# A change to a kernel

A Trainium2 kernel in raw Bass. Each change is traced through the code before it is run; then its result is given, and at the end why.

## The inputs

From the reference program:

~~~python
kernel_name = 'mk_perceiver_d4_seqx_r4_002b12'
~~~

The reference program's inputs, by name, type and shape:

~~~text
x: float32 [8, 64, 256]
ctx_1024: float32 [8, 1601, 256]
fside_SxS2_0: float32 [64, 1601]
mask_Bx1xSxS2_bk0: bool [8, 1, 64, 1601]
mask_BxS2_bk0: bool [8, 1601]
L0_xattn_W_pts: float32 [256, 16]
L0_xattn_b_pts: float32 [16]
L0_xattn_W_w: float32 [256, 16]
L0_xattn_b_w: float32 [16]
L0_xattn_W_k: float32 [256, 256]
L0_xattn_b_k: float32 [256]
L0_xattn_W_v: float32 [256, 256]
L0_xattn_b_v: float32 [256]
L0_xattn_W_o: float32 [256, 256]
L0_xattn_b_o: float32 [256]
L0_attn_w_qkv: float32 [768, 256]
L0_attn_b_qkv: float32 [768]
L0_attn_w_out: float32 [256, 256]
L0_attn_b_out: float32 [256]
L0_ffn_Wr: float32 [256, 8]
L0_ffn_br: float32 [8]
L0_ffn_W_up: float32 [4, 256, 682]
L0_ffn_b_up: float32 [4, 682]
L0_ffn_W_down: float32 [8, 682, 256]
L0_ffn_b_down: float32 [8, 256]
L1_xattn_W_q: float32 [256, 256]
L1_xattn_W_k: float32 [256, 256]
L1_xattn_W_v: float32 [256, 256]
L1_xattn_W_proj: float32 [256, 256]
L1_xattn_b_proj: float32 [256]
L1_attn_ln0_g: float32 [256]
L1_attn_ln0_b: float32 [256]
L1_attn_pre_g: float32 [256]
L1_attn_pre_b: float32 [256]
L1_attn_post_g: float32 [256]
L1_attn_post_b: float32 [256]
L1_attn_tm_decay: float32 [1024]
L1_attn_tm_first: float32 [1024]
L1_attn_tm_mix_k: float32 [256]
L1_attn_tm_mix_v: float32 [256]
L1_attn_tm_mix_r: float32 [256]
L1_attn_tm_Wk: float32 [256, 1024]
L1_attn_tm_Wv: float32 [256, 1024]
L1_attn_tm_Wr: float32 [256, 1024]
L1_attn_tm_Wo: float32 [1024, 256]
L1_attn_cm_mix_k: float32 [256]
L1_attn_cm_mix_r: float32 [256]
L1_attn_cm_Wk: float32 [256, 1024]
L1_attn_cm_Wv: float32 [1024, 256]
L1_attn_cm_Wr: float32 [256, 256]
L1_ffn_w_freq_real: float32 [256, 256]
L1_ffn_w_freq_imag: float32 [256, 256]
L1_ffn_bias: float32 [256]
L2_xattn_g1: float32 [256]
L2_xattn_b1: float32 [256]
L2_xattn_g2: float32 [256]
L2_xattn_b2: float32 [256]
L2_xattn_Wq: float32 [256, 1024]
L2_xattn_Wkv: float32 [256, 2048]
L2_xattn_Wout: float32 [1024, 256]
L2_attn_rkv_w: float32 [1536, 256]
L2_attn_out_w: float32 [256, 512]
L2_attn_time_decay: float32 [256]
L2_attn_time_first: float32 [256]
L2_attn_time_decay_rev: float32 [256]
L2_attn_time_first_rev: float32 [256]
L2_ffn_router_w: float32 [8, 256]
L2_ffn_expert_gate: float32 [8, 256, 512]
L2_ffn_expert_up: float32 [8, 256, 512]
L2_ffn_expert_down: float32 [8, 512, 256]
L2_ffn_shared_gate: float32 [256, 512]
L2_ffn_shared_up: float32 [256, 512]
L2_ffn_shared_down: float32 [512, 256]
L3_xattn_Wq: float32 [256, 256]
L3_xattn_bq: float32 [256]
L3_xattn_Wk: float32 [256, 256]
L3_xattn_Wv: float32 [256, 256]
L3_xattn_Wo: float32 [256, 256]
L3_xattn_bo: float32 [256]
L3_xattn_scale_mul_log: float32 [1, 16, 1, 1]
L3_attn_Wq: float32 [256, 1024]
L3_attn_Wk: float32 [256, 256]
L3_attn_Wv: float32 [256, 256]
L3_attn_Wo: float32 [1024, 256]
L3_ffn_gate_w: float32 [32, 256]
L3_ffn_gate_bias: float32 [32]
L3_ffn_w_gate: float32 [32, 128, 256]
L3_ffn_w_up: float32 [32, 128, 256]
L3_ffn_w_down: float32 [32, 256, 128]
L3_ffn_sh_gate: float32 [256, 256]
L3_ffn_sh_up: float32 [256, 256]
L3_ffn_sh_down: float32 [256, 256]
~~~

## The kernel

This version passes the check below. Parts that the changes do not touch are left out, as marked.

~~~python
from contextlib import ExitStack
import concourse.bass as bass
from concourse import mybir
F32 = mybir.dt.float32
F16 = mybir.dt.float16
I32 = mybir.dt.int32
U32 = mybir.dt.uint32
U8 = mybir.dt.uint8
BF16 = mybir.dt.bfloat16
ALU = mybir.AluOpType
ACT = mybir.ActivationFunctionType
AX = mybir.AxisListType
P = 128
B, S, D = 8, 64, 256
# ... lines 15 to 17 left out
NK = 1601
# ... lines 19 to 25 left out
        self.sem, self.n, self.loop = sem, 0, None
# ... lines 27 to 41 left out
        self.sem, self.at = sem, {n: i + 1 for i, n in enumerate(names)}
# ... lines 43 to 72 left out
    def sem(self, name):
        sem = self.nc.alloc_semaphore(name)
        self.sems.setdefault(name.split("_")[0], []).append(sem)
        return sem
# ... lines 77 to 95 left out
    def run(self, nc, link, dst, src, part=P, steps=("moments", "inverse", "scaling"), paced=None):
# ... lines 97 to 176 left out
def layer_0_xattn(k):
# ... lines 178 to 185 left out
    sem = lambda n: k.sem("l0x_" + n)
# ... lines 187 to 195 left out
    with ExitStack() as c:
# ... lines 197 to 239 left out
        with nc.Block() as block:
# ... lines 241 to 353 left out
            def _(act):
# ... lines 355 to 372 left out
                def weigh(t):
                    act.wait_ge(scored, t + 1)
                    nc.scalar.activation(att[:], below[:], ACT.Exp, scale=float(D) ** -0.5).then_inc(att_exp, 1)
                high(0)
                for n in range(NT * PAIRS):
# ... lines 378 to 392 left out
                    if t > 0 and m == 0:
                        weigh(t - 1)
                weigh(NT - 1)
# ... lines 396 to 398 left out
            def _(dve):
# ... lines 400 to 426 left out
                link(v.reciprocal(wsum[:], wsum[:]))
# ... lines 428 to 442 left out
                def score(n):
                    t, m = divmod(n, PAIRS)
                    dve.wait_ge(k_made, n + 1)
                    v.tensor_tensor(prod[:, n % 2, :, :], two(PS[:, K_BANK + n % 2, :]),
                                    qk[:, t, :].unsqueeze(1).to_broadcast([P, 2, D]), ALU.mult).then_inc(k_used, 1)
                    dve.wait_ge(k_used, n + 1)
                    link(v.tensor_reduce(energy[:, t % 2, 2 * m:2 * m + 2, :],
                                         prod[:, n % 2, :, :].rearrange("p x (h d) -> p x h d", h=H), AX.X, ALU.add))
# ... lines 451 to 458 left out
                def shares(t):
                    dve.wait_ge(att_exp, t + 1)
                    link(v.tensor_reduce(emax[:], att[:].rearrange("p n h -> p h n"), AX.X, ALU.add))
                    link(v.reciprocal(emax[:], emax[:]))
                    link(v.tensor_tensor(att[:], att[:], emax[:].unsqueeze(1).to_broadcast([P, NP, H]), ALU.mult))
                def weigh(t, part):
                    dve.wait_ge(v_copied, (t + 1) * PAIRS)
                    at = slice(part * QUARTER, (part + 1) * QUARTER)
                    mine = heads(val[:, t % SLOTS, at, :])
                    return v.tensor_tensor(mine, mine, att[:, at, :].rearrange("p n h -> p (n h)").unsqueeze(2).to_broadcast(
                        [P, QUARTER * H, DH]), ALU.mult)
                def even(t):
                    link(weigh(t, 2))
# ... lines 472 to 488 left out
                def tail(t, m):
                    if m == 1:
                        shares(t)
                    elif m == 2:
                        link(weigh(t, 1))
                    elif m == 3:
                        weigh(t, 3).then_inc(odd_weighed, 1)
                        dve.wait_ge(odd_weighed, t + 1)
                    elif m == 4:
                        link(weigh(t, 0))
# ... lines 499 to 505 left out
                for n in range(NT * PAIRS):
# ... lines 507 to 509 left out
                    score(n)
# ... lines 511 to 550 left out
def layer_0_attn(k):
    nc, PS, w = k.nc, k.PS, k.l0a_weights
    DH = D // H
    R = H // 2
# ... lines 555 to 562 left out
    sem = lambda n: k.sem("l0a_" + n)
# ... lines 564 to 569 left out
    logs, ratio, angle, distance, score = sem("logs"), sem("ratio"), sem("angle"), sem("distance"), sem("score")
# ... lines 571 to 573 left out
    with ExitStack() as c:
# ... lines 575 to 607 left out
        with nc.Block() as block:
# ... lines 609 to 623 left out
            def _(pe):
# ... lines 625 to 708 left out
                pe.wait_ge(score, 1)
# ... lines 710 to 747 left out
            def _(act):
# ... lines 749 to 799 left out
                for p0, p1 in UNITS:
                    nc.scalar.activation(few(a, p0, p1), few(g, p0, p1), ACT.Exp, scale=-3.2).then_inc(score, 1)
# ... lines 802 to 807 left out
            def _(dve):
# ... lines 809 to 900 left out
                for u, (p0, p1) in enumerate(UNITS):
                    dve.wait_ge(score, u + 1)
                    at = slice(2 * p0, 2 * p1)
                    n = 2 * (p1 - p0) * R
                    inv = nc_inv[:, at, :].rearrange("p b r -> p (b r)")
                    link(v.tensor_reduce(inv, few(a, p0, p1).rearrange("p (n s) -> p n s", s=S), AX.X, ALU.add))
                    link(v.reciprocal(inv, inv))
# ... lines 908 to 910 left out
                    link(v.tensor_tensor(out[:, :, :, DH], inv.unsqueeze(2).to_broadcast([P, n, 2]),
# ... lines 912 to 916 left out
                for u, (t0, t1) in enumerate(UNITS):
# ... lines 918 to 923 left out
                    link(v.reciprocal(low_d, low_d))
# ... lines 925 to 932 left out
def layer_0_ffn(k):
    nc, PS, ins = k.nc, k.PS, k.ins
    E, F, G = 8, 682, 4
    TOP = TOK // E
    FC = (F + P - 1) // P
    FULL = (FC - 1) * P
# ... lines 939 to 954 left out
    with ExitStack() as c:
# ... lines 956 to 981 left out
        with nc.Block() as block:
            @block.sync
            def _(sp):
# ... lines 985 to 991 left out
                for g in range(G):
                    sp.dma_start(w_up[:, g, :, :], ins["L0_ffn_W_up"][g].rearrange("(c p) n -> p c n", p=P)).then_inc(up_loaded[g], 16)
                    for e in range(2 * g, 2 * g + 2):
                        wd = ins["L0_ffn_W_down"][e]
                        sp.dma_start(w_down[:, e, 0:FC - 1, :],
                                     wd[0:FULL, :].rearrange("(f p) n -> p f n", p=P)).then_inc(down_loaded[g], 16)
                        sp.dma_start(w_down[0:width[-1], e, FC - 1, :], wd[FULL:F, :]).then_inc(down_loaded[g], 16)
# ... lines 999 to 1120 left out
            def _(dve):
# ... lines 1122 to 1132 left out
                link(v.reciprocal(zs[:], zs[:]))
# ... lines 1134 to 1249 left out
        self.scale = sb("scale", [P, 1])
# ... lines 1251 to 1266 left out
        link = self.k.pool_link.on(pool)
# ... lines 1268 to 1343 left out
def layer_2_ffn(k):
    nc, PS, ins = k.nc, k.PS, k.ins
    E, FF = 8, 512
    PER = FF // P
    st = Stages(k.sem("l2f_stage"), ["xn", "xn_psum", "xn_t", "xn_low", "logits", "top", "score", "scaled", "scaled_psum",
# ... lines 1349 to 1351 left out
    with ExitStack() as c:
# ... lines 1353 to 1360 left out
        score = k.sb(c, "l2f_score", [P, NT])
# ... lines 1362 to 1368 left out
        with nc.Block() as block:
# ... lines 1370 to 1374 left out
            def _(pool):
# ... lines 1376 to 1380 left out
                st.end(nc.gpsimd.tensor_copy(where_f[:], where[:, :, 0]), "score")
# ... lines 1382 to 1409 left out
            def _(act):
# ... lines 1411 to 1415 left out
                st.wait(act, "score")
                link = k.act_link.on(act)
                link(nc.scalar.activation(score[:], best[:, :, 0], ACT.Sigmoid))
                for t in range(NT):
                    last = nc.scalar.activation(xn[:, t, :], xn[:, t, :], ACT.Copy, scale=score[:, t:t + 1])
# ... lines 1421 to 1435 left out
            def _(dve):
# ... lines 1437 to 1452 left out
                st.wait(dve, "score")
# ... lines 1454 to 1463 left out
def layer_3_ffn(k):
    nc, PS, ins = k.nc, k.PS, k.ins
    E, G, TOP_G, SCALE = 32, 8, 4, 2.5
    PER = E // G
# ... lines 1468 to 1470 left out
    with ExitStack() as c:
# ... lines 1472 to 1477 left out
        sc = k.sb(c, "l3f_sc", [P, NT, G, PER])
# ... lines 1479 to 1482 left out
        before = k.sb(c, "l3f_before", [P, G, G])
# ... lines 1484 to 1494 left out
        with nc.Block() as block:
# ... lines 1496 to 1544 left out
            def _(dve):
# ... lines 1546 to 1555 left out
                flat = sc[:].rearrange("p t g n -> p t (g n)")
                link(v.tensor_tensor(flat, scores[:], b_r[:].unsqueeze(1).to_broadcast([P, NT, E]), ALU.add))
                v.tensor_tensor(hi[:], sc[:, :, :, 0:2], sc[:, :, :, 2:4], ALU.max)
                link(v.tensor_tensor(lo[:], sc[:, :, :, 0:2], sc[:, :, :, 2:4], ALU.min))
# ... lines 1560 to 1580 left out
                link(v.tensor_tensor(sc[:].rearrange(in_group), sc[:].rearrange(in_group),
# ... lines 1582 to 1592 left out
                link(v.reciprocal(wsum[:], wsum[:]))
# ... lines 1594 to 1602 left out
def layer_1_attn(k):
# ... lines 1604 to 1607 left out
    sem = lambda n: k.sem("l1a_" + n)
# ... lines 1609 to 1619 left out
    with ExitStack() as c:
# ... lines 1621 to 1664 left out
        with nc.Block() as block:
# ... lines 1666 to 1808 left out
            def _(dve):
# ... lines 1810 to 1841 left out
                def invert(j):
                    dve.wait_ge(den_made, j + 1)
                    v.reciprocal(den[:, j % 2, :], den[:, j % 2, :]).then_inc(inverted, 1)
# ... lines 1845 to 1906 left out
        before = k.sb(c, "l2a_before", [P, TOK])
# ... lines 1908 to 2032 left out
        nc, link = self.k.nc, self.k.pool_link.on(pool)
# ... lines 2034 to 2038 left out
def layer_3_attn(k):
    nc, PS, ins, w = k.nc, k.PS, k.ins, k.l3a_weights
    DH, KVH = 64, 4
    R = H // 2
# ... lines 2043 to 2048 left out
    sem = lambda n: k.sem("l3a_" + n)
# ... lines 2050 to 2057 left out
    with ExitStack() as c:
# ... lines 2059 to 2076 left out
        rsum = sb("rsum", [P, B, R])
# ... lines 2078 to 2082 left out
        with nc.Block() as block:
# ... lines 2084 to 2257 left out
            def _(dve):
# ... lines 2259 to 2277 left out
                def weigh(b):
                    dve.wait_ge(exped, b + 1)
                    link(v.tensor_reduce(rsum[:, b, :], rows(p[:, b, :]), AX.X, ALU.add))
                    link(v.tensor_scalar(rsum[:, b, :], rsum[:, b, :], TINY, None, ALU.max))
                    link(v.reciprocal(rsum[:, b, :], rsum[:, b, :]))
                    v.tensor_tensor(rows(p[:, b, :]), rows(p[:, b, :]), rsum[:, b, :].unsqueeze(2).to_broadcast([P, R, S]),
                                    ALU.mult).then_inc(weighted, 1)
# ... lines 2285 to 2300 left out
                weigh(0)
# ... lines 2302 to 2304 left out
                weigh(1)
                query(1, 3)
                for b in range(2, B):
                    shift(b)
                    weigh(b)
# ... lines 2310 to 2321 left out
def context_attention(k, name, normed, finished, later=None):
    nc, PS, ins = k.nc, k.PS, k.ins
    DH = D // H
    R = H // 2
# ... lines 2326 to 2395 left out
    turned_made, biased, exp_done, summed, raw_copied = (k.sem(f"{name}_{s}") for s in (
        "turned_made", "biased", "exp_done", "summed", "raw_copied"))
# ... lines 2398 to 2404 left out
    with ExitStack() as c_:
# ... lines 2406 to 2474 left out
        with nc.Block() as block:
# ... lines 2476 to 2532 left out
            def _(pool):
# ... lines 2534 to 2551 left out
                def make_bias(b):
                    pool.wait_ge(bias_loaded, (b + 1) * BIAS_LOADS)
                    if b >= 2:
                        pool.wait_ge(turned_made, (b - 1) * STEPS)
                        pool.wait_ge(biased, vector_count(b - 1, 0, 0))
                    hold()
                    link(nc.gpsimd.tensor_scalar(bias[:, b % 2, :], mask8[:], -MASKED, MASKED, ALU.mult, ALU.add))
                    nc.gpsimd.tensor_scalar(bias_t[:, b % 2, :, :], mask_t[:], -MASKED, MASKED, ALU.mult, ALU.add).then_inc(bias_made, 1)
                    pool.wait_ge(bias_made, b + 1)
# ... lines 2561 to 2576 left out
                else:
                    make_bias(0)
                for b in range(1, B):
# ... lines 2580 to 2587 left out
                    else:
                        make_bias(b)
# ... lines 2590 to 2593 left out
            def _(pe):
# ... lines 2595 to 2680 left out
                def turned(b, m, g):
                    e = (b * KT + m) * G2 + g
                    n = key_rows(m)
                    if e >= G2:
# ... lines 2685 to 2687 left out
                        else:
                            pe.wait_ge(exp_done, e - G2 + 1)
# ... lines 2690 to 2702 left out
                def values(b, m, g):
                    n = key_rows(m)
                    pe.wait_ge(exp_done, (b * KT + m) * G2 + g + 1)
# ... lines 2706 to 2736 left out
            def _(act):
# ... lines 2738 to 2831 left out
                def exp(b, m, g):
# ... lines 2833 to 2843 left out
                    nc.scalar.activation(to, of, ACT.Exp, scale=1.0 / S_SCALE).then_inc(exp_done, 1)
# ... lines 2845 to 2855 left out
            def _(dve):
# ... lines 2857 to 2870 left out
                def item(it):
# ... lines 2872 to 2977 left out
                    elif kind == "E":
# ... lines 2979 to 2982 left out
                        link(v.reciprocal(rec[:, b % 2, :], back[:, :, F]))
# ... lines 2984 to 2994 left out
                    e = (b * KT + m) * G2 + g
                    n = key_rows(m)
                    dve.wait_ge(turned_made, e + 1)
                    if e >= 2 * G2:
                        dve.wait_ge(summed, e - 2 * G2 + 1)
                    v.tensor_tensor(pT[0:n, (b * KT + m) % 2, g, :].rearrange("p (u s) -> p u s", s=S),
                                    PS[0:n, S_BANK + g, :].rearrange("p (u s) -> p u s", s=S),
                                    bias_t[0:n, 0 if normed else b % 2, m, :].unsqueeze(1).to_broadcast([n, BANK // S, S]),
                                    ALU.add).then_inc(biased, 1)
                for it in prepared:
                    item(it)
                for b in range(B):
                    for m in range(KT):
                        for g in range(G2):
                            if m in ON_VECTOR:
                                add_bias(b, m, g)
                            for it in step_before(b, m * G2 + g):
                                item(it)
                for it in tail:
                    item(it)
def layer_1_xattn(k):
    context_attention(k, "l1x", normed=False, finished=("l0x", "l0a", "l0f"))
def layer_3_xattn(k):
    k.l3a_weights = GroupedWeights(k)
    context_attention(k, "l3x", normed=True, finished=("l2x", "l2a"), later=k.l3a_weights)
def layer_2_xattn(k):
    nc, PS, ins = k.nc, k.PS, k.ins
    DH = 64
    R = H // 2
    HALF_R = R // 2
    KEYS = NK + S
    FULL = NK // P * P
    LAST = NK - 1
    GROUP = 4
    TG = (KT + GROUP - 1) // GROUP
    S_SCALE = 2.0 ** 8
    LN_SP = 8.317766166719343
    cols = column_groups(NK)
    LAT = NK - cols[-1][0]
    T_BANK, PREP, ACC = 4, 6, 7
    POST_BANK = T_BANK + 1
    VALUES_AT = 7
    NT1 = KT + 1
    FIRST_BANKS = 6
    K_ = lambda c, j: ("K", c, j)
    Q_ = lambda c, j: ("Q", c, j)
    opening = [K_(c, j) for j in range(len(cols)) for c in range(NC)] + [Q_(0, 0), Q_(1, 0), Q_(0, 1), Q_(1, 1)]
    G = len(opening)
    early_fills = {(2, 0): [Q_(0, 0)], (2, 1): [Q_(1, 0)], (3, 0): [K_(0, 0)], (3, 1): [K_(1, 0), K_(0, 1)],
                   (4, 0): [K_(1, 1)], (4, 1): [K_(0, 2), K_(1, 2)], (5, 0): [K_(0, 3)], (5, 1): [K_(1, 3)],
                   (6, 0): [Q_(0, 1)], (6, 1): [Q_(1, 1)]}
    late_fills = {(0, 1): [K_(0, 0)], (1, 0): [K_(1, 0)], (1, 1): [K_(0, 1)], (2, 0): [K_(1, 1)], (2, 1): [K_(0, 2)],
                  (3, 0): [K_(1, 2)], (3, 1): [K_(0, 3)], (4, 0): [K_(1, 3)], (4, 1): [Q_(0, 0)], (5, 0): [Q_(1, 0)],
                  (6, 0): [Q_(0, 1)], (7, 0): [Q_(1, 1)]}
    def fills(b, r, place):
        return (late_fills if b else early_fills).get((r, place), []) if b + 1 < B else []
    made_as = {(0, g): i for i, g in enumerate(opening)}
    for b_ in range(B - 1):
        for r_ in range(R):
            for place_ in range(2):
                for g_ in fills(b_, r_, place_):
                    made_as[b_ + 1, g_] = len(made_as)
    def ready(b, r):
        groups = [
            g for g in opening if (g[0] == "Q" and g[2] == r // HALF_R) or (g[0] == "K" and r == 0)]
        return 1 + max(made_as[b, g] for g in groups)
    keys_taken = lambda b: 1 + max(made_as[b, g] for g in opening if g[0] == "K")
    parts = [range(j * GROUP, min((j + 1) * GROUP, KT)) for j in range(TG)]
    NP_ = len(parts)
    st = Stages(k.sem("l2x_stage"), ["lat", "lat_psum", "lat_t", "lat_tokens", "lat_t_low", "lat_tokens_low",
                                     "projected", "added"])
    paced = k.sem("l2x_paced")
    q_made, q_copied = k.sem("l2x_q_made"), k.sem("l2x_q_copied")
    loaded = {n: k.sem(f"l2x_loaded_{n}") for n in ("q", "k", "rest")}
    affine_loaded, vec_loaded = k.sem("l2x_affine_loaded"), k.sem("l2x_vec_loaded")
    ctx_loaded = [k.sem(f"l2x_ctx_loaded{s}") for s in range(2)]
    zeroed, scaled, weighted, rows_made, last_made, rows_split = (k.sem(f"l2x_{s}") for s in (
        "zeroed", "scaled", "weighted", "rows_made", "last_made", "rows_split"))
    mask_loaded, bias_made = k.sem("l2x_mask_loaded"), k.sem("l2x_bias_made")
    q_blocks = k.sem("l2x_q_blocks")
# ... lines 3075 to 3081 stand in the diff
        sb = lambda n, shape, dt=F32: k.sb(c_, f"l2x_{n}", shape, dt)
        wkT = sb("wkT", [P, R, D])
        wv = sb("wv", [P, NC, R * P])
        wo = sb("wo", [P, R, D])
        vec = {n: sb(n, [P, D]) for n in ("g1", "b1")}
        oT = sb("oT", [P, R, TOK])
        early = oT[:].rearrange("p r n -> p (r n)")
        wq = early[:, 0:NC * R * P].rearrange("p (c n) -> p c n", c=NC)
        xn = early[:, 2048:3072].rearrange("p (t d) -> p t d", t=NT)
        lat = early[:, 3072:4096].rearrange("p (t d) -> p t d", t=NT)
        latT_h = sb("latT_h", [P, NC, TOK], F16)
        latT_l = sb("latT_l", [P, NC, TOK], F16)
        lat2 = sb("lat2", [P, B, 2, D], F16)
        qT = sb("qT", [P, R, TOK])
        qb = sb("qb", [P, R, 2, S])
        qth = sb("qth", [P, NC, R, P], F16)
        qtl = sb("qtl", [P, NC, R, P], F16)
        rows = sb("rows", [P, 2, NT1, D])
        last_row = sb("last_row", [P, 2, D])
        kh = sb("kh", [P, 2, NC, NK], F16)
        kl = sb("kl", [P, 2, NC, NK], F16)
        rows2 = sb("rows2", [P, 2, KT, 2, D], F16)
        mask8 = sb("mask8", [P, NK], U8)
        bias = sb("bias", [P, KEYS])
        sc = [sb(f"sc{q}", [P, KEYS]) for q in range(2)]
        latT = sc[0][:, 0:NC * TOK].rearrange("p (c n) -> p c n", c=NC)
        lat_even = sc[1][S:P, 0:NT * D].rearrange("p (t d) -> p t d", t=NT)
        gb = [sc[1][:, (4 + j) * D:(5 + j) * D] for j in range(2)]
        rmax = sb("rmax", [P, 2])
        shift = sb("shift", [P, 2])
        rsum = sb("rsum", [P, 2])
        inv = sb("inv", [P, 1])
        last_p = sb("last_p", [P, 1])
        pth = sb("pth", [P, KT, P], F16)
        ptl = sb("ptl", [P, KT, P], F16)
        last_mean = sb("last_mean", [P, D])
        mean = sb("mean", [P, D])
        meanT = sb("meanT", [P, NC, P])
        tick = sb("tick", [1, 1])
        one = sb("one", [P, NT1])
        norm = Norm(k, c_, "l2x_norm")
        row_norm = Norm(k, c_, "l2x_row_norm", n=NT1)
        for layer in ("l1x", "l1a", "l1f"):
            k.retire(layer)
        with nc.Block() as block:
            @block.sync
            def _(sp):
                def load_ctx(b):
                    to, of, sem = rows[:, b % 2, :, :], ins["ctx_1024"][b], ctx_loaded[b % 2]
                    sp.dma_start(to[:, 0:KT - 1, :], of[0:FULL, :].rearrange("(m p) d -> p m d", p=P)).then_inc(sem, 16)
                    sp.dma_start(to[0:NK - FULL, KT - 1, :], of[FULL:NK, :]).then_inc(sem, 16)
                    sp.dma_start(to[:, KT, :], of[LAST:NK, :].to_broadcast([P, D])).then_inc(sem, 16)
                def load_mask(b):
                    for to, at, n in ((0, 0, FULL), (FULL, LAST, 1), (FULL + 1, FULL, LAST - FULL)):
                        sp.dma_start(mask8[:, to:to + n],
                                     ins["mask_BxS2_bk0"][b].rearrange("(a n) -> a n", a=1)[:, at:at + n].to_broadcast([P, n])
                                     ).then_inc(mask_loaded, 16)
                sp.dma_start(gb[0], row(ins["L2_xattn_g2"]).to_broadcast([P, D])).then_inc(affine_loaded, 16)
                sp.dma_start(gb[1], row(ins["L2_xattn_b2"]).to_broadcast([P, D])).then_inc(affine_loaded, 16)
                sp.dma_start(wq, chunked(ins["L2_xattn_Wq"])).then_inc(loaded["q"], 16)
                sp.wait_ge(zeroed, 1)
                load_ctx(0)
                for n in vec:
                    sp.dma_start(vec[n][:], row(ins["L2_xattn_" + n]).to_broadcast([P, D])).then_inc(vec_loaded, 16)
                sp.dma_start(wkT[:], chunked(ins["L2_xattn_Wk_t"])).then_inc(loaded["k"], 16)
                load_mask(0)
                for to, n in ((wv, "Wv"), (wo, "Wout")):
                    sp.dma_start(to[:], chunked(ins["L2_xattn_" + n])).then_inc(loaded["rest"], 16)
                load_ctx(1)
                for b in range(1, B):
                    sp.wait_ge(bias_made, b)
                    load_mask(b)
                    if b + 1 < B:
                        sp.wait_ge(rows_split, b)
                        sp.wait_ge(prep_made, keys_taken(b - 1))
                        load_ctx(b + 1)
            @block.gpsimd
            def _(pool):
                link = k.pool_link.on(pool)
                link(nc.gpsimd.memset(one[:], 1.0))
                wide = lambda a, n: a[:].unsqueeze(1).to_broadcast([P, n, D])
                def weigh_rows(b, j):
# ... lines 3164 to 3174 left out
                    if j == NP_ - 1:
                        if b >= 2:
                            pool.wait_ge(last_done, R * (b - 1))
# ... lines 3178 to 3202 left out
            def _(pe):
# ... lines 3204 to 3273 left out
                def unit(b, r):
                    u = b * R + r
                    q = u % 2
                    def turn(g):
# ... lines 3278 to 3281 left out
                        for m in parts[g]:
                            at = m * P + (m == KT - 1)
                            last = nc.tensor.transpose(PS[:, T_BANK + g % 2, (m % GROUP) * P:(m % GROUP + 1) * P],
                                                       sc[q][:, at:at + P], k.ident[:])
                        last.then_inc(turned, 1)
                    pe.wait_ge(exp_done, u + 1)
                    if u == 0:
                        pe.wait_ge(prep_read, G)
                        pe.wait_ge(loaded["rest"], 32)
                    turn(0)
                    turn(1)
                    for group in fills(b, r, 0):
                        prepare(group, b + 1)
                    more = u + 2 < B * R
                    if more:
                        pe.wait_ge(scored, u + 2)
                        scores(b + (r + 2) // R, (r + 2) % R, 0)
                    for g in range(2, TG):
                        turn(g)
                    if more:
                        scores(b + (r + 2) // R, (r + 2) % R, 1)
                    for group in fills(b, r, 1):
                        prepare(group, b + 1)
                    pe.wait_ge(pt_low, (u + 1) * TG)
                    pe.wait_ge(sums_copied, u)
                    if u > 0:
                        turn_means(u - 1)
                    if r == 0:
                        pe.wait_ge(rows_split, b + 1)
                    for m in range(KT):
                        if u > 0 and m == VALUES_AT:
                            values(u - 1, (r - 1) % R)
                        nc.tensor.matmul(PS[:, ACC, :], pth[:, m, :], rows2[:, b % 2, m, :, :], start=(m == 0), stop=False)
                        last = nc.tensor.matmul(PS[:, ACC, 0:D], ptl[:, m, :], rows2[:, b % 2, m, 0, :], start=False,
                                                stop=(m == KT - 1))
                    last.then_inc(sums_made, 1)
                for i, group in enumerate(opening[0:-2]):
                    prepare(group, 0, i % FIRST_BANKS)
                st.wait(pe, "lat_tokens_low")
                pe.wait_ge(prep_read, G - 2)
                for part in range(2):
                    scores(0, 0, part)
                for i, group in enumerate(opening[-2:], G - 2):
                    prepare(group, 0, i % FIRST_BANKS)
                pe.wait_ge(scored, 1)
                for part in range(2):
                    scores(0, 1, part)
                for b in range(B):
                    for r in range(R):
                        unit(b, r)
                pe.wait_ge(post_read, 2 * B * R - 2)
                turn_means(B * R - 1)
                values(B * R - 1, R - 1)
                pe.wait_ge(post_read, 2 * B * R)
                st.end(project_tokens(k, two_banks(k, 0), [oT[:, r, :] for r in range(R)],
                                      [wo[:, r, :] for r in range(R)]), "projected")
            @block.scalar
            def _(act):
                st.wait(act, "lat_psum")
                nc.scalar.activation(latT, PS[:, 0:NC, :], ACT.Copy)
                st.end(nc.scalar.activation(latT_h[:], PS[:, 0:NC, :], ACT.Copy), "lat_t")
                st.wait(act, "lat_t")
                by_half = lat2[S:P].rearrange("p (t g) j d -> p t g j d", g=2)
                nc.scalar.activation(lat_even, lat[0:S], ACT.Copy)
                nc.scalar.activation(by_half[:, :, 0, 0, :], lat[0:S], ACT.Copy)
                st.end(nc.scalar.activation(by_half[:, :, 1, 0, :], lat[S:P], ACT.Copy), "lat_tokens")
                for r in range(R):
                    act.wait_ge(q_made, r + 1)
                    nc.scalar.activation(qT[:, r, :], PS[:, r, :], ACT.Copy, scale=float(DH) ** -0.5).then_inc(q_copied, 1)
                def make_blocks(b):
                    act.wait_ge(q_copied, R)
                    for g in range(2):
                        last = nc.scalar.activation(qb[:, :, g, :], qT[:].rearrange("p r (b s) -> p r b s", s=S)[:, :, b, :],
                                                    ACT.Copy, scale=k.mask64[:, g:g + 1])
                    last.then_inc(q_blocks, 1)
                def prepare(group, b, bank=PREP):
                    kind, c, j = group
                    act.wait_ge(prep_made, made_as[b, group] + 1)
                    if kind == "K":
                        at, n = cols[j]
                        nc.scalar.activation(kh[:, b % 2, c, at:at + n], PS[:, bank, 0:n], ACT.Copy).then_inc(prep_high, 1)
                    else:
                        nc.scalar.activation(qth[:, c, j * HALF_R:(j + 1) * HALF_R, :].rearrange("p r n -> p (r n)"),
                                             PS[:, bank, :], ACT.Copy, scale=S_SCALE).then_inc(prep_high, 1)
                def exp(u):
                    q = u % 2
                    act.wait_ge(scored, u + 1)
                    nc.scalar.activation(sc[q][:, 0:KEYS], sc[q][:, 0:KEYS], ACT.Exp, bias=shift[:, q:q + 1], scale=1.0 / S_SCALE,
# ... lines 3370 to 3375 stand in the diff
                        act.wait_ge(sums_copied, n)
                    nc.scalar.activation(last_mean[:], last_row[:, n // R % 2, :], ACT.Copy, scale=last_p[:]).then_inc(last_done, 1)
                def copy_means(n):
                    act.wait_ge(post_made, 2 * n + 1)
                    nc.scalar.activation(meanT[:], PS[:, POST_BANK, 0:D].rearrange("p (c n) -> p c n", c=NC),
                                         ACT.Copy).then_inc(post_read, 1)
                def keep_heads(n):
                    b, r = n // R, n % R
                    act.wait_ge(post_made, 2 * n + 2)
                    for g in range(2):
                        half = slice(g * S, (g + 1) * S)
                        last = nc.scalar.activation(oT[half].rearrange("p r (b s) -> p r b s", s=S)[:, r, b, :],
                                                    PS[half, POST_BANK, g * S:(g + 1) * S], ACT.Copy)
                    last.then_inc(post_read, 1)
                def unit(b, r):
                    u = b * R + r
                    def high(g):
                        act.wait_ge(turned, u * TG + g + 1)
                        m = parts[g]
# ... lines 3395 to 3402 stand in the diff
                        prepare(group, b + 1)
                    if u + 1 < B * R:
                        exp(u + 1)
                    for g in range(2, TG):
                        high(g)
                    for group in fills(b, r, 1):
                        prepare(group, b + 1)
# ... lines 3410 to 3415 stand in the diff
                for i, group in enumerate(opening[0:-2]):
                    prepare(group, 0, i % FIRST_BANKS)
                exp(0)
                for i, group in enumerate(opening[-2:], G - 2):
                    prepare(group, 0, i % FIRST_BANKS)
# ... lines 3421 to 3427 stand in the diff
            def _(dve):
                link = k.dve_link.on(dve)
                v = nc.vector
                v.memset(rows[S:P, :, KT - 1, :], 0.0).then_inc(zeroed, 1)
                v.memset(bias[:, NK:KEYS], 0.0)
                by_token = lambda a: a.unsqueeze(1).to_broadcast([P, NT, D])
                link(norm.run(nc, link, xn, k.X))
                link(norm.run(nc, link, lat, xn, paced=paced))
                dve.wait_ge(affine_loaded, 16 * 2)
                link(v.tensor_tensor(lat, lat, by_token(gb[0]), ALU.mult))
                st.end(v.tensor_tensor(lat, lat, by_token(gb[1]), ALU.add), "lat")
                def prepare(group, b, bank=PREP):
                    kind, c, j = group
                    dve.wait_ge(prep_high, made_as[b, group] + 1)
                    if kind == "K":
                        at, n = cols[j]
                        v.tensor_tensor(kl[:, b % 2, c, at:at + n], PS[:, bank, 0:n], kh[:, b % 2, c, at:at + n],
                                        ALU.subtract).then_inc(prep_read, 1)
                    else:
                        flat = lambda a: a[:, c, j * HALF_R:(j + 1) * HALF_R, :].rearrange("p r n -> p (r n)")
                        v.scalar_tensor_tensor(flat(qtl), PS[:, bank, :], S_SCALE, flat(qth), ALU.mult,
                                               ALU.subtract).then_inc(prep_read, 1)
                def make_bias(b):
                    dve.wait_ge(mask_loaded, (b + 1) * 48)
                    v.tensor_scalar(bias[:, 0:NK], mask8[:], -LOWEST, LOWEST, ALU.mult, ALU.add).then_inc(bias_made, 1)
                def moments(b, tiles):
                    dve.wait_ge(ctx_loaded[b % 2], 48 * (b // 2 + 1))
                    for t in tiles:
                        last = v.bn_stats(row_norm.stats[:, t, :], rows[:, b % 2, t, :])
                    link(last)
                    for t in tiles:
                        last = v.bn_aggr(row_norm.mv[:, t, :], row_norm.stats[:, t, :])
                    link(last)
                def inverse():
                    link(v.tensor_scalar(row_norm.var[:], row_norm.mv[:, :, 1], LN_EPS, None, ALU.add))
                    rsqrt(nc, link, row_norm.rstd[:], row_norm.var[:], row_norm.tmp[:])
                def scale(b, j):
                    m = parts[j]
                    for t in range(m[0], m[-1] + 1 + (j == NP_ - 1)):
                        last = v.tensor_scalar(rows[:, b % 2, t, :], rows[:, b % 2, t, :], row_norm.mv[:, t, 0:1],
                                               row_norm.rstd[:, t:t + 1], ALU.subtract, ALU.mult)
                    last.then_inc(scaled, 1)
                    if b == 0:
                        dve.wait_ge(scaled, j + 1)
                        dve.wait_ge(vec_loaded, 32)
                        n = len(m) + (j == NP_ - 1)
                        at = rows[:, 0, m[0]:m[0] + n, :]
                        v.tensor_tensor(at, at, vec["g1"][:].unsqueeze(1).to_broadcast([P, n, D]), ALU.mult).then_inc(weighted, 1)
                def score(u):
                    q = u % 2
                    dve.wait_ge(scores_made, u + 1)
# ... lines 3479 to 3485 stand in the diff
                    v.tensor_scalar(shift[:, q:q + 1], rmax[:, q:q + 1], -1.0 / S_SCALE, LN_SP, ALU.mult,
# ... lines 3487 to 3494 stand in the diff
                    link(v.scalar_tensor_tensor(mean[:], PS[:, ACC, 0:D], inv[:], last_mean[:], ALU.mult, ALU.add))
                    v.scalar_tensor_tensor(mean[:], PS[:, ACC, D:2 * D], inv[:], mean[:], ALU.mult,
                                           ALU.add).then_inc(sums_copied, 1)
                def beside(b, r):
                    x = b + 2
                    if x < B:
                        if b == 0 and r in (4, 5, 6):
                            moments(x, range(5 * (r - 4), min(5 * (r - 3), NT1)))
                        if b > 0 and r in (2, 3, 4, 5):
                            moments(x, range(4 * (r - 2), min(4 * (r - 1), NT1)))
                        if r == 6:
                            inverse()
                        if r == 7:
# ... lines 3508 to 3515 stand in the diff
                        elif r == 0:
                            moments(x, range(7))
                        elif r == 1:
                            moments(x, range(7, NT1))
                            inverse()
                            scale(x, 0)
                        elif r == 2:
                            for j in range(1, NP_):
                                scale(x, j)
                def unit(b, r):
                    u = b * R + r
                    def low(g):
                        dve.wait_ge(pt_high, u * TG + g + 1)
                        m = parts[g]
                        v.tensor_tensor(ptl[:, m[0]:m[0] + len(m), :],
# ... lines 3531 to 3540 stand in the diff
                    for group in fills(b, r, 0):
                        prepare(group, b + 1)
                    for g in range(2, TG):
# ... lines 3544 to 3549 stand in the diff
                for j in range(NP_):
                    scale(0, j)
                make_bias(0)
                for i, group in enumerate(opening[0:-2]):
                    prepare(group, 0, i % FIRST_BANKS)
# ... lines 3555 to 3564 stand in the diff
LAYERS = [layer_0_xattn, layer_0_attn, layer_0_ffn, layer_1_xattn, layer_1_attn, layer_1_ffn, layer_2_xattn, layer_2_attn,
          layer_2_ffn, layer_3_xattn, layer_3_attn, layer_3_ffn]
def laid_out(inputs):
    import numpy as np
    a = {name: np.asarray(value) for name, value in inputs.items()}
    a["x"] = a["x"].reshape(TOK, D)
    def heads(w):
        return w.reshape(H // 2, 2, D // H, D).transpose(1, 0, 2, 3).reshape(2, P, D)
    def columns(v):
        n = v.shape[-1]
        chunks = (n + P - 1) // P
        full = np.zeros(v.shape[:-1] + (chunks * P,), v.dtype)
        full[..., :n] = v
        return np.moveaxis(full.reshape(v.shape[:-1] + (chunks, P)), -1, 0)
    a["L0_ffn_b_up_columns"] = columns(a.pop("L0_ffn_b_up"))
    def odd_heads_last(v):
        return v.reshape(v.shape[:-1] + (H // 2, 2, D // H)).swapaxes(-2, -3).reshape(v.shape)
    qkv, qkv_bias = a.pop("L0_attn_w_qkv").T, a.pop("L0_attn_b_qkv")
    a["L0_attn_w_qkv_t"] = np.concatenate([qkv[:, :2 * D], odd_heads_last(qkv[:, 2 * D:])], axis=1)
    a["L0_attn_b_qkv"] = np.concatenate([qkv_bias[:2 * D], odd_heads_last(qkv_bias[2 * D:])])
    a["L0_attn_w_out_t"] = a.pop("L0_attn_w_out").T
    def units(gate, up, down):
        e, _, f = gate.shape
        cut = lambda w: w.reshape(e, NC, P, f // P, P).transpose(0, 3, 2, 1, 4).reshape(e * f // P, P, D)
        return np.concatenate([cut(gate), cut(up), down.reshape(e * f // P, P, D)], axis=2)
    for name in ("pre_g", "pre_b", "post_g", "post_b", "tm_mix_k", "tm_mix_v", "tm_mix_r", "cm_mix_k", "cm_mix_r",
                 "tm_decay", "tm_first"):
        a[f"L1_attn_{name}_columns"] = columns(a.pop(f"L1_attn_{name}"))
    for name in ("time_decay", "time_first", "time_decay_rev", "time_first_rev"):
        a[f"L2_attn_{name}_columns"] = columns(a.pop(f"L2_attn_{name}"))
    a["L2_attn_rkv_w_t"] = a.pop("L2_attn_rkv_w").T
    a["L2_attn_out_w_t"] = a.pop("L2_attn_out_w").T
    keys = a.pop("L3_attn_Wk").reshape(D, 4, 1, 64)
    a["L3_attn_Wk_twice"] = np.concatenate([keys, keys], axis=2).reshape(D, 2 * D)
    a["L3_attn_Wo_pairs"] = a.pop("L3_attn_Wo").reshape(4, 2, 2, 64, D).transpose(0, 2, 1, 3, 4).reshape(8, P, D)
    a["L2_ffn_router_w_t"] = a.pop("L2_ffn_router_w").T
    a["L2_ffn_units"] = np.concatenate([
        units(a.pop("L2_ffn_expert_gate"), a.pop("L2_ffn_expert_up"), a.pop("L2_ffn_expert_down")),
        units(a.pop("L2_ffn_shared_gate")[None], a.pop("L2_ffn_shared_up")[None], a.pop("L2_ffn_shared_down")[None])])
    a["L3_ffn_gate_w_t"] = a.pop("L3_ffn_gate_w").T
    turned = lambda name: a.pop(name).swapaxes(-1, -2)
    a["L3_ffn_units"] = np.concatenate([
        units(turned("L3_ffn_w_gate"), turned("L3_ffn_w_up"), turned("L3_ffn_w_down")),
        units(turned("L3_ffn_sh_gate")[None], turned("L3_ffn_sh_up")[None], turned("L3_ffn_sh_down")[None])])
    a["ctx_t"] = a["ctx_1024"].transpose(0, 2, 1)
    for name in ("W_q", "W_k", "W_v"):
        a[f"L1_xattn_{name}_t"] = a.pop(f"L1_xattn_{name}").T
    a["L1_xattn_W_proj_t_heads"] = heads(a.pop("L1_xattn_W_proj").T)
    both = a.pop("L2_xattn_Wkv")
    a["L2_xattn_Wk_t"] = both[:, :4 * D].T
    a["L2_xattn_Wv"] = both[:, 4 * D:]
    a["L3_xattn_Wo_heads"] = heads(a.pop("L3_xattn_Wo"))
    a["L3_xattn_scale_mul_log_row"] = a.pop("L3_xattn_scale_mul_log").reshape(H)
    tiled = lambda v: np.ascontiguousarray(np.moveaxis(columns(v), 0, -3).swapaxes(-1, -2))
    a["fside_columns"] = tiled(a["fside_SxS2_0"])
    a["mask_columns"] = tiled(a["mask_Bx1xSxS2_bk0"][:, 0])
    n = np.arange(D)
    turns = 2.0 * np.pi * (np.outer(n, n) % D) / D
    a["dft_cos"] = np.cos(turns).astype(np.float32)
    a["dft_sin"] = np.sin(turns).astype(np.float32)
    a["dft_minus_sin"] = -a["dft_sin"]
    return {name: np.ascontiguousarray(value) for name, value in a.items()}
def build(nc, ins, out, which=None):
    with ExitStack() as ctx:
        k = Core(nc, ctx, ins)
        setup(k)
        for i in range(len(LAYERS)) if which is None else which:
            LAYERS[i](k)
        finish(k, out)
def kernel(**inputs):
    import concourse.bacc as bacc
    from concourse.bass_utils import run_bass_kernel_spmd
    nc = bacc.Bacc("TRN2", target_bir_lowering=False, num_devices=1)
    arrays, ins = {}, {}
    for name, a in laid_out(inputs).items():
        arrays[f"in_{name}_dram"] = a
        ins[name] = nc.dram_tensor(f"in_{name}_dram", a.shape, mybir.dt.from_np(a.dtype), kind="ExternalInput").ap()
    out = nc.dram_tensor("out_0_dram", (TOK, D), F32, kind="ExternalOutput").ap()
    build(nc, ins, out)
    run = run_bass_kernel_spmd(nc, [arrays], core_ids=[0])
    return run.results[0]["out_0_dram"].reshape(B, S, D)
~~~

## The check

Each version is built for the chip and then run in the instruction-level simulator with its race detector on. The run must end, and the outputs must be finite and agree with the reference within bounds. A version can fail by a data race, a semaphore race, a deadlock, NaN or inf, wrong values, a read of memory that it has not written, or a refusal by the build. The simulator fills memory that was never written with NaN and refuses most reads of bytes that still belong to an earlier tile.

## Change 1, to the kernel above

~~~diff
--- before.py
+++ after.py
@@ -3075,7 +3075,7 @@
     prep_made, prep_high, prep_read = (k.sem(f"l2x_prep_{s}") for s in ("made", "high", "read"))
     scores_made, scored, exp_done = (k.sem(f"l2x_{s}") for s in ("scores_made", "scored", "exp_done"))
     turned, pt_high, pt_low = (k.sem(f"l2x_{s}") for s in ("turned", "pt_high", "pt_low"))
-    weighed, last_done = k.sem("l2x_weighed"), k.sem("l2x_last_done")
+    weighed, last_taken, last_done = k.sem("l2x_weighed"), k.sem("l2x_last_taken"), k.sem("l2x_last_done")
     sums_made, sums_copied = k.sem("l2x_sums_made"), k.sem("l2x_sums_copied")
     post_made, post_read = k.sem("l2x_post_made"), k.sem("l2x_post_read")
     with ExitStack() as c_:
@@ -3370,6 +3370,8 @@
                                          accum_out=rsum[:, q:q + 1]).then_inc(exp_done, 1)
                 def last_means(n):
                     act.wait_ge(weighed, n + 1)
+                    nc.scalar.activation(last_p[:], sc[n % 2][:, FULL:FULL + 1], ACT.Copy, scale=inv[:]).then_inc(last_taken, 1)
+                    act.wait_ge(last_taken, n + 1)
                     if n % R == 0:
                         act.wait_ge(last_made, n // R + 1)
                     if n > 0:
@@ -3395,8 +3397,6 @@
                         nc.scalar.activation(
                             pth[:, m[0]:m[0] + len(m), :],
                             PS[:, T_BANK + g % 2, 0:len(m) * P].rearrange("p (m n) -> p m n", n=P), ACT.Copy).then_inc(pt_high, 1)
-                    if u > 0:
-                        last_means(u - 1)
                     high(0)
                     high(1)
                     for group in fills(b, r, 0):
@@ -3410,6 +3410,7 @@
                     if u > 0:
                         copy_means(u - 1)
                         keep_heads(u - 1)
+                    last_means(u)
                     if r == 1 and b + 1 < B:
                         make_blocks(b + 1)
                 make_blocks(0)
@@ -3421,7 +3422,6 @@
                 for b in range(B):
                     for r in range(R):
                         unit(b, r)
-                last_means(B * R - 1)
                 copy_means(B * R - 1)
                 keep_heads(B * R - 1)
             @block.vector
@@ -3479,7 +3479,7 @@
                     if u % R == 0:
                         dve.wait_ge(bias_made, u // R + 1)
                     if u >= 2:
-                        dve.wait_ge(weighed, u - 1)
+                        dve.wait_ge(last_taken, u - 1)
                     v.memset(tick[:], 0.0)
                     link(v.tensor_tensor_reduce(sc[q][:, 0:KEYS], PS[:, 0:len(cols), :].rearrange("p b n -> p (b n)")[:, 0:KEYS],
                                                 bias[:], 1.0, LOWEST, ALU.add, ALU.max, rmax[:, q:q + 1]))
@@ -3487,8 +3487,9 @@
                                     ALU.add).then_inc(scored, 1)
                 def weigh(n):
                     q = n % 2
-                    link(v.reciprocal(inv[:], rsum[:, q:q + 1]))
-                    v.tensor_tensor(last_p[:], sc[q][:, FULL:FULL + 1], inv[:], ALU.mult).then_inc(weighed, 1)
+                    dve.wait_ge(exp_done, n + 1)
+                    v.reciprocal(inv[:], rsum[:, q:q + 1]).then_inc(weighed, 1)
+                    dve.wait_ge(weighed, n + 1)
                 def make_means(n):
                     dve.wait_ge(sums_made, n + 1)
                     dve.wait_ge(last_done, n + 1)
@@ -3508,8 +3509,6 @@
                             scale(x, 0)
                     x = b + 1
                     if x < B:
-                        if r == 6:
-                            make_bias(x)
                         if b > 0:
                             for j in {0: (1,), 1: (2, 3)}.get(r, ()):
                                 scale(x, j)
@@ -3531,10 +3530,6 @@
                                         PS[:, T_BANK + g % 2, 0:len(m) * P].rearrange("p (m n) -> p m n", n=P),
                                         pth[:, m[0]:m[0] + len(m), :], ALU.subtract).then_inc(pt_low, 1)
                     if u > 0:
-                        weigh(u - 1)
-                    if u + 1 < B * R:
-                        score(u + 1)
-                    if u > 0:
                         make_means(u - 1)
                     low(0)
                     low(1)
@@ -3544,6 +3539,11 @@
                         low(g)
                     for group in fills(b, r, 1):
                         prepare(group, b + 1)
+                    weigh(u)
+                    if r == R - 2 and b + 1 < B:
+                        make_bias(b + 1)
+                    if u + 2 < B * R:
+                        score(u + 2)
                     beside(b, r)
                 moments(0, range(NT1))
                 inverse()
@@ -3555,10 +3555,10 @@
                 score(0)
                 for i, group in enumerate(opening[-2:], G - 2):
                     prepare(group, 0, i % FIRST_BANKS)
+                score(1)
                 for b in range(B):
                     for r in range(R):
                         unit(b, r)
-                weigh(B * R - 1)
                 make_means(B * R - 1)
                 st.wait(dve, "projected")
                 st.end(add_to_latents(k, 0), "added")
~~~

### Trace

1. Hunks in order.
- New semaphore `last_taken`.
- ACT `last_means(n)`: now writes `last_p` from `sc[n % 2]` and `inv`, increments `last_taken` and waits on it.
- ACT `unit`: `last_means(u - 1)` leaves the start; `last_means(u)` goes after `copy_means(u-1)` and `keep_heads(u-1)`. The call after the loop goes.
- DVE `score(u)`: guard is now `last_taken >= u - 1`.
- DVE `weigh(n)`: waits `exp_done`, writes `inv`, increments `weighed` and waits on it; it no longer writes `last_p`.
- `beside`: `make_bias` removed.
- DVE `unit`: `weigh(u-1)` and `score(u+1)` leave the start; `weigh(u)`, `make_bias(b+1)` at r = R-2 and `score(u+2)` come before `beside`.
- Prologue gains `score(1)`; epilogue loses `weigh(B*R-1)`.

2. Sizes. NK = 1601 gives FULL = 1536. Batch tables use r up to 7, so R = 8 fits; with KT = 13, TG = 4. Units run u = 0..63. Scores occupy banks 0 to 3, turns banks 4 and 5, PREP 6, ACC 7.

3. Is every score made once? The prologue gives 0 and 1; unit u gives u+2 under `if u + 2 < B * R`, hence 2..63. `scored` still counts in order. `weigh` and `last_means` run for 0..63 in the loops, so the two epilogue removals leave no gap.

4. Can the start lock up? PE issues scores(0,0), then the last two opening groups, then `pe.wait_ge(scored, 1)`, then scores(0,1). DVE runs score(0), the two prepares, then score(1) waiting `scores_made >= 2`. ACT runs exp(0) and the same two prepares. PE's path to scores(0,1) needs only score(0) and those earlier items. The old unit 0 began with score(1) too, so its aliases in `sc[1]` (`gb`, `lat_even`) are overwritten at the same DVE position; PE reaches scores(0,0) only after `lat_tokens_low`.

5. Unit 0, by hand. PE: `exp_done >= 1`, turns 0 and 1, `scored >= 2` (the prologue's score(1)), scores(0,2) part 0, turns 2 and 3, part 1, then `pt_low >= 4`. ACT: highs 0 and 1, exp(1) on `scored >= 2`, highs 2 and 3, then last_means(0) on `weighed >= 1`. DVE: lows 0 to 3, weigh(0) on `exp_done >= 1`, score(2) on `last_taken >= 1` and `scores_made >= 3`. ACT takes last_p without needing score(2); PE part 1 needs no score(2). No cycle.

6. Middle unit u = 10 (b=1, r=2). DVE make_means(9) waits `sums_made >= 10` and `last_done >= 10`. The first comes at the end of PE unit 9, whose lows are finished; the second from ACT last_means(9), needing weigh(9), already issued at DVE unit 9's end. ACT last_means(10) waits `weighed >= 11` and `sums_copied >= 10`, both DVE unit 10 items preceding score(12). PE's accumulation needs `sums_copied >= 10`, from that same first item. PE's values(9) needs copy_means(9), which ACT does before last_means(10). The order closes.

7. Does score(u+2) overwrite `sc[q]` too soon? Three earlier users exist. exp(u): weigh(u) waited `exp_done >= u+1`. The transposes: low(3) waited `pt_high`, which ACT incremented after `turned` for the last group. The last_p read: `last_taken >= u+1`, that is `u - 1` with the argument u+2. The new guard matches the moved reader exactly. `shift` and `rmax` of that half were last read by exp(u), closed by the same `exp_done`.

8. `inv` is one column. weigh(u) writes it; ACT reads it after `weighed >= u+1`; make_means(u) reads it on DVE at the start of unit u+1, after the self-wait `dve.wait_ge(weighed, n + 1)`. The skill page on the VectorE says program order alone does not make such a read safe, so that wait matters and is present. weigh(u+1) overwrites after make_means(u), which waited `last_done >= u+1`, later in ACT order than the last_p read and its `last_taken` wait. make_means(u) and weigh(u+1) have all the lows between them, and the lows' waits on `pt_high`, which go back through ACT and PE's turns, likely order the pair.

9. `last_p`: its new writer and its reader are both on ACT; `act.wait_ge(last_taken, n + 1)` stands before the `scale=last_p[:]` read. The next write, in last_means(n+1), waits `weighed >= n+2`; weigh(n+1) follows make_means(n), which waited `last_done >= n+1`, the completion of the earlier reader. Operands are SBUF [P,1] with a per-partition pointer scale, a form ScalarE takes. `last_mean` is overwritten only after `sums_copied >= n`, when make_means(n-1) has read it.

10. `rsum`: exp(u+1) in ACT unit u writes the half that weigh(u-1) read. exp(u+1) waits `scored >= u+2`, and score(u+1) follows weigh(u-1) and its self-wait. The accumulator value is read by weigh only after `exp_done`.

11. `pth` lost the early last_means wait in front of high(0). PE reads of unit u-1 precede the turns of unit u on PE, and high waits `turned >= u*TG + g + 1`; matmuls complete in program order. `ptl` is protected by make_means(u-1) waiting `sums_made`, still ahead of low(0).

12. `bias` is single. At r = 6 make_bias(b+1) comes after score(8b+7), made at the end of unit r = 5, and before score(8(b+1)), which waits `bias_made >= b+2`. For b = 0: score(7) in unit 5, make_bias(1) and score(8) in unit 6. With R - 2 = 6 no score of the old batch follows. The mask wait is 96, from load_mask(1) after `bias_made >= 1`. For b = 1 load_mask(2) follows load_ctx(2), which needs rows_split 1 and the opening keys, long past. At b = 7 the guard skips.

13. Are prepared keys ready for score(8)? scores(1,0) is issued in PE unit 6; K groups and Q half 0 of batch 1 end at place (5,1), and DVE's prepares for them end in unit 5. Row scaling for the late fills sits in `beside` of an earlier unit: K(0,1) at (1,1) uses scale(x,1) from r = 0. Moving score ahead of `beside` adds no need in the other direction.

14. `last_made` is now wanted in unit (b,0) rather than (b,1). Pool's visible wait for batch b is `last_done >= R*(b-1)`: for b = 2 it is 8, reached at the end of ACT unit 7. All scales for batch b end in unit (b-1,1) (batch 1 by unit (0,2), batch 0 in the prologue). Pool's remaining lines are left out, but PE in the same unit already waits `rows_split >= b+1`.

15. The PSUM reads of score(u+2) cover banks 0 to 3; PE's next write there, scores(u+3), waits `scored >= u+3`. One extra semaphore is allocated; the total cannot be formed, and older layers are retired first.

16. Last unit 63: weigh(63), no score; ACT last_means(63) gives `last_done` 64; make_means(63) finds `sums_made` 64. PE's `post_read >= 126` comes from keep_heads(62), ahead of last_means(63).

17. Forecast: a pass. The riskiest new access is ACT's read of `sc[n % 2]` with `inv` against DVE's score(n+2) and weigh(n+1); `dve.wait_ge(last_taken, u - 1)` and make_means' `last_done` wait close it. What remains is the omitted waits of the turns and Pool.

Verdict before the run: it passes the check (chance of passing: 88 in 100).

### Result

The version passed the check. It also gave the right result on a Trainium2 chip.

## Why change 1 passed

A near version deadlocked:

~~~text
DeadlockException: Deadlock detected!
simulate(): machine quiescent with 50 timeline(s) still parked — deadlock:
  core 0 I-10860: parked on SemWait { wait: SyncWait { sync_type: semaphore, id: 163, ant_name: Some("l2x_bias_made"), wait_mode: sem_ge_imm, wait_value: Some(2), wait_reg: None }, receive_overhead_ns: 0 }
  core 0 I-10969: parked on SemWait { wait: SyncWait { sync_type: semaphore, id: 157, ant_name: Some("l2x_scaled"), wait_mode: sem_ge_imm, wait_value: Some(9), wait_reg: None }, receive_overhead_ns: 35 }
[cut]
~~~

From that version to this one:

~~~diff
--- before.py
+++ after.py
@@ -3510,6 +3510,4 @@
                     x = b + 1
                     if x < B:
-                        if r == 6:
-                            make_bias(x)
                         if b > 0:
                             for j in {0: (1,), 1: (2, 3)}.get(r, ()):
@@ -3543,4 +3541,6 @@
                         prepare(group, b + 1)
                     weigh(u)
+                    if r == R - 2 and b + 1 < B:
+                        make_bias(b + 1)
                     if u + 2 < B * R:
                         score(u + 2)
~~~

The easiest place to break was the order of `make_bias` and `score` on the DVE queue. `score(u)` waits `dve.wait_ge(bias_made, u // R + 1)` at each batch's first unit. Only DVE's `make_bias` increments `bias_made`.

With the new prefetch, unit (0,6) calls `score(8)`, which needs `bias_made` at 2. `if r == R - 2 and b + 1 < B: make_bias(b + 1)` stands just before it, so the second increment comes first. It is also late enough: `score(7)`, the last reader of batch 0's bias, ran in unit 5.

The near version left `make_bias(x)` in `beside`, which follows `score(u + 2)`. DVE then waited in `score(8)` for an increment queued behind that wait. The message shows a wait for `l2x_bias_made` at 2. SP waits for that value as well, before `load_mask(2)`, and the message names no engine, so its line may be either wait.

`l2x_scaled` at 9 fits a consequence: 4 increments for each of batches 0 and 1 make 8, and the ninth is `scale(2, 0)` in `beside(0, 7)`, never reached. That waiter is likely Pool; its wait is left out.

The deciding rule comes from the code: one in-order queue cannot wait for its own later increment.

The trace in hindsight. The forecast was right. Step 12 decided it: it places `score(7)` in unit 5 and `make_bias(1)` before `score(8)` in unit 6, the order that the near version lacks. Steps 7 to 9 close the `sc`, `inv` and `last_p` reuse; their counts hold on recount, as do 96 for the mask wait and 126 for `post_read`.

Step 7 has one false detail. `exp(u)` reads `shift` but not `rmax`; `rmax` is read on DVE by the `tensor_scalar` that makes `shift`. `exp(u)` waits for that instruction's `scored` increment, so the same `exp_done` still closes the reuse. The last clause of step 15 is too wide: the printed loop that retires the l1 layers stands after the l2x semaphores are allocated. Neither slip changes the forecast.

Steps 14 and 17 leaned on omitted Pool and turn lines. The clean run settles those doubts for the checker, and the right result on the chip shows no harm there. Step 13 also rests on Pool and PE preparation lines that are not printed.

To carry over. When a step that waits on a semaphore is moved earlier on an in-order engine queue, check that every increment it needs from that same queue is still issued before it, above all at batch boundaries where the wait value rises.
